# A change to a kernel

A Trainium2 kernel in raw Bass. Each change is traced through the code before it is run; then its result is given, and at the end why.

## The inputs

The reference program's inputs, by name, type and shape:

~~~text
L0_attn_hidden_states: float32 [8, 256, 256]
L0_attn_Wi: float32 [256, 256]
L0_attn_Wf: float32 [256, 256]
L0_attn_Wg: float32 [256, 256]
L0_attn_g_norm_weight: float32 [256]
L0_attn_Wo: float32 [256, 256]
L0_ffn_gate_w: float32 [8, 256]
L0_ffn_router_bias: float32 [8]
L0_ffn_W1: float32 [8, 256, 176]
L0_ffn_W3: float32 [8, 256, 176]
L0_ffn_W2: float32 [8, 176, 256]
L0_ffn_sw1: float32 [352, 256]
L0_ffn_sw3: float32 [352, 256]
L0_ffn_sw2: float32 [256, 352]
L1_attn_Wq: float32 [256, 256]
L1_attn_bq: float32 [256]
L1_attn_Wk: float32 [256, 256]
L1_attn_bk: float32 [256]
L1_attn_Wv: float32 [256, 256]
L1_attn_bv: float32 [256]
L1_attn_Wo: float32 [256, 256]
L1_attn_bo: float32 [256]
L1_ffn_gate_w: float32 [256, 16]
L1_ffn_expert_bias: float32 [16]
L1_ffn_shared_gate_w: float32 [256, 128]
L1_ffn_shared_up_w: float32 [256, 128]
L1_ffn_shared_down_w: float32 [128, 256]
L1_ffn_experts_gate_up: float32 [16, 256, 256]
L1_ffn_experts_down: float32 [16, 128, 256]
~~~

## The kernel

This version passes the check below. Parts that the changes do not touch are left out, as marked.

~~~python
import numpy as np
import concourse.bass as bass
from concourse import mybir
from contextlib import ExitStack
F32 = mybir.dt.float32
F16 = mybir.dt.float16
I32 = mybir.dt.int32
ALU = mybir.AluOpType
ACT = mybir.ActivationFunctionType
AX = mybir.AxisListType
P = 128
D = 256
KD = D // P
R = 8
SPACE = 2048 + P
B, S = 8, 256
BT = S // P
T = B * S
NTT = T // P
GT = 4
NG = NTT // GT
# ... lines 22 to 24 left out
HD = D // HEADS
# ... lines 26 to 31 left out
        self.E, self.H, self.SH = experts, hidden, shared
        self.TILES = (2 * T + (P - 1) * experts) // P
# ... lines 34 to 36 left out
        self.KS = [min(P, shared - k) for k in range(0, shared, P)]
MOE0 = Moe(8, 176, 352)
MOE1 = Moe(16, 128, 128)
MAXE = 16
Q = 32
def macaron_kernel(nc, a, out):
    ctx = ExitStack()
    with ctx:
# ... lines 45 to 48 left out
        X = sb("X", [P, NTT, D])
        XT = sb("XT", [P, KD, T])
        XN = sb("XN", [P, NTT, D])
        Y2 = sb("Y2", [P, NTT, D])
        ident = sb("ident", [P, P])
        ones = sb("ones", [P, P])
        ones16 = sb("ones16", [P, P], F16)
        before16 = sb("before16", [P, P], F16)
# ... lines 57 to 67 left out
        LAYERS = {}
        for n, m in (("f0", MOE0), ("f1", MOE1)):
            w2 = w2_at[:, :].rearrange("p (k e d) -> p k e d", k=len(m.KH), e=m.E)
            LAYERS[n] = dict(
                m=m,
                router=sb(n + "_router", [P, KD, Q]),
                bias=sb(n + "_bias", [P, m.E]),
# ... lines 75 to 87 left out
        st = sb("st", [P, NTT, 6])
# ... lines 89 to 116 left out
        lgT = c(P)
        f_score = c(NTT * MAXE)
# ... lines 119 to 121 left out
        f_oh = [c(NTT * MAXE), c(NTT * MAXE)]
        f_m16 = c(NG, (GT + 1) * MAXE, dt=F16)
        f_pos = c(GT * MAXE)
        f_carry = [c(MAXE) for _ in range(2)]
# ... lines 126 to 138 left out
        f_ge = c(MAXE)
        f_first = c(1)
        f_list = c(2)
# ... lines 142 to 147 stand in the diff
        hh = [c(176) for _ in range(2)]
        hT = [c(2, P) for _ in range(2)]
        ys = [c(D) for _ in range(R)]
# ... lines 151 to 160 left out
        at = 0
# ... lines 162 to 172 left out
        g_sq = c(2, KD, GW)
        g_gw = [c(GW) for _ in range(KD)]
        g_ms = c(NTT)
# ... lines 176 to 181 stand in the diff
        pm = [c(2, S) for _ in range(2)]
        pT = [c(2, S) for _ in range(2)]
        fT = c(2, KD, S)
# ... lines 185 to 188 left out
        bank = [ctx.enter_context(nc.psum_tensor(f"bank{i}", [P, 512], F32)) for i in range(8)]
        x_rows = nc.dram_tensor("slot_rows", (MAXE * SPACE, D), F32, kind="Internal").ap()
        y_slots = nc.dram_tensor("result_slots", (MOE1.TILES * P, D), F32, kind="Internal").ap()
        y_rows = {n: nc.dram_tensor(n + "_result_rows", (2 * T + L["m"].TILES * P, D), F32, kind="Internal").ap()
# ... lines 193 to 198 left out
        for n in ("f0", "h", "f1", "a"):
            if n in LAYERS:
                L = LAYERS[n]
# ... lines 202 to 220 left out
        def loaded(eng, name):
            eng.wait_ge(*loads[name])
# ... lines 223 to 240 left out
        def stage(number, kind, prev):
# ... lines 242 to 249 left out
            if mixes:
                m = LAYERS[kind]["m"]
                nk, tiles = len(m.KS), m.TILES
# ... lines 253 to 264 left out
            else:
                totals |= dict(q_psum=B, q=B * KD, k_psum=B, k=B * KD, v_psum=B, v=B, s_psum=B * KD,
                               f_psum=B * KD, fT=B * KD, o_psum=B, bo=NG, exp=B * 2 * HEADS, pm=B * 2 * HEADS)
                totals |= {k: B * HEADS for k in ("mx", "nm", "ri", "pT_psum")}
                totals |= dict(pT0=B * KD, pT1=B * KD)
            got = {k: count(k, n) for k, n in totals.items()}
            got |= {k: [count(f"{k}{q}", n) for q, n in enumerate(each)] for k, each in lists.items()}
            got |= dict(kind=kind, prev=prev, mixes=mixes, nd=nd, x_new=count(f"x_new{number % 2}", NTT))
            return got
        stages, prev = [], None
        kinds = ["f0", "h", "f0", "f1", "a", "f1"]
# ... lines 276 to 281 stand in the diff
            if t < nd:
                eng.wait_ge(*s["xn_dve"](nd * g + t + 1))
            else:
# ... lines 285 to 288 left out
        HELD_UP = {len(MOE0.KS): 11, len(MOE1.KS): NG}
# ... lines 290 to 296 left out
        def rounds(eng, tiles, body, more=0, ahead=None):
            ahead = ahead or (lambda j, n: None)
# ... lines 299 to 317 left out
        def _(sp):
            x_dram = a["x"].rearrange("(g t p) d -> g p t d", g=NG, p=P)
            def load_x(g):
                sp.dma_start(X[:, g * GT:(g + 1) * GT, :], x_dram[g]).then_inc(x_in[g], 16)
# ... lines 322 to 325 left out
            sp.wait_ge(routers_set, len(LAYERS))
# ... lines 327 to 334 left out
            for n, s in enumerate(stages):
                if not s["mixes"]:
                    continue
                tiles = LAYERS[s["kind"]]["m"].TILES
                held = {}
                E = LAYERS[s["kind"]]["m"].E
# ... lines 341 to 364 left out
                first = y_rows[s["kind"]][0:T, :].rearrange("(u t p) d -> u p t d", t=2, p=P)
                second = y_rows[s["kind"]][T:2 * T, :].rearrange("(u t p) d -> u p t d", t=2, p=P)
                for u in range(2 * NG):
                    sp.dma_start(XN[:, 2 * u:2 * u + 2, :], first[u]).then_inc(s["y_in"][u].sem, 16)
                    sp.dma_start(Y2[:, 2 * u:2 * u + 2, :], second[u]).then_inc(s["y_in"][u].sem, 16)
# ... lines 370 to 373 left out
            for u in range(2 * NG):
                sp.wait_ge(*last["x_new"](2 * (u + 1)))
                sp.dma_start(out_t[u], X[:, 2 * u:2 * u + 2, :]).then_inc(out_stored, 16)
            sp.wait_ge(out_stored, 16 * 2 * NG)
        @block.gpsimd
        def _(pool):
            for n in LAYERS:
                pool.memset(LAYERS[n]["router"][:, :, :], 0.0).then_inc(routers_set, 1)
# ... lines 382 to 386 left out
            for n, s in enumerate(stages):
                if not s["mixes"]:
                    continue
                tiles = LAYERS[s["kind"]]["m"].TILES
                for g in range(NG):
                    pool.wait_ge(*s["slotted"](g + 1))
# ... lines 393 to 395 left out
                pool.wait_ge(*s["rows"](1))
# ... lines 397 to 399 left out
                follows = stages[n + 1] if n + 1 < len(stages) else None
                if follows and follows["kind"] == "a":
                    pool.wait_ge(*follows["xn_act"](NTT))
                    for g in range(NG):
                        span = slice(GT * g, GT * (g + 1))
                        pool.tensor_tensor(X[:, span, :], X[:, span, :], abo[:, :].unsqueeze(1).broadcast_to((P, GT, D)),
                                           ALU.add).then_inc(follows["bo"].sem, 1)
        @block.scalar
        def _(act):
            act.wait_ge(eps_set, 1)
            act.activation(unused[:, :], epsc[:, :], ACT.Sqrt)
            def stdev(s, g):
                act.wait_ge(*s["aggr"](g + 1))
                act.activation(sd[:, bass.ds(g * GT, GT)], mv[:, bass.ds(g * GT, GT), 1], ACT.Sqrt,
                               bias=epsc[:, :]).then_inc(s["stdev"].sem, 1)
            def normalise(s, g):
                act.wait_ge(*s["shift"](g + 1))
                for i in range(GT * g + s["nd"], GT * (g + 1)):
                    act.activation(XN[:, i, :], X[:, i, :], ACT.Identity, scale=rs[:, i:i + 1],
                                   bias=shift[:, i:i + 1]).then_inc(s["xn_act"].sem, 1)
            def copy_pair(s, g, h, b):
                act.wait_ge(*s["xT_psum"](2 * g + h + 1))
                at = (GT * g + 2 * h) * P
                act.activation(XT[:, :, at:at + 2 * P], bank[b][:, :].rearrange("p (k n) -> p k n", k=KD),
                               ACT.Copy).then_inc(s["xT"].sem, 1)
            def copy_pairs(s, g, banks):
                copy_pair(s, g, 0, banks[0])
                copy_pair(s, g, 1, banks[1])
            def copy_xT(s, g, t, banks=2):
                act.wait_ge(*s["xT_psum"](GT * g + t + 1))
# ... lines 430 to 471 stand in the diff
                    if after(j, 2):
                        act.wait_ge(*s["r_up"](j - 1))
                    act.activation(xsT[q % 2], bank[q % 2][:, 0:D].rearrange("p (k n) -> p k n", k=KD),
                                   ACT.Copy).then_inc(s["r_xT"].sem, 1)
# ... lines 476 to 480 left out
                def y(j, q, r):
# ... lines 482 to 484 left out
                    act.activation(ys[q], bank[6 + q % 2][:, 0:D], ACT.Copy).then_inc(s["r_y"].sem, 1)
# ... lines 486 to 497 left out
            def recurrence(s):
                def first(g):
                    for c in range(KD):
# ... lines 501 to 505 left out
                        act.activation(g_keep[c], f, ACT.Sigmoid).then_inc(s["keep"].sem, 1)
                        act.activation(g_in[c], f, ACT.Sigmoid, scale=-1.0).then_inc(s["in_"].sem, 1)
                        act.wait_ge(*s["i_psum"](n + 1))
                        act.activation(g_si[c], i, ACT.Sigmoid).then_inc(s["si"].sem, 1)
# ... lines 510 to 518 left out
                        act.activation(g_gw[c], gate, ACT.Copy, scale=hnorm[:, c:c + 1]).then_inc(s["gw"].sem, 1)
# ... lines 520 to 522 left out
                def mean_squares(half):
                    act.wait_ge(*s["ms_psum"](2 * half + 2))
                    act.activation(g_ms[:, 2 * GT * half:2 * GT * (half + 1)], bank[1][:, 2 * GT * half:2 * GT * (half + 1)],
                                   ACT.Sqrt, scale=1.0 / D, bias=epsc[:, :]).then_inc(s["ms"].sem, 1)
                def second(g):
                    for c in range(KD):
# ... lines 529 to 532 left out
                        act.activation(g_so[c], g_o[c], ACT.Sigmoid).then_inc(s["so"].sem, 1)
# ... lines 534 to 537 left out
                stdev(s, 1)
                for g in range(NG):
                    first(g)
                    if g + 2 < NG:
                        stdev(s, g + 2)
                    if g == 2:
                        mean_squares(0)
# ... lines 545 to 550 stand in the diff
                        act.activation(qT[:, side, c, :], bank[1][:, c * S:(c + 1) * S], ACT.Identity,
                                       bias=abq[:, c:c + 1]).then_inc(s["q"].sem, 1)
                def keys(b, side):
                    act.wait_ge(*s["k_psum"](b + 1))
                    for c in range(KD):
                        act.activation(kT[:, side, c, :], bank[1][:, c * S:(c + 1) * S], ACT.Identity,
                                       bias=abk[:, c:c + 1]).then_inc(s["k"].sem, 1)
# ... lines 558 to 567 left out
                def copy_pT(b, c):
# ... lines 569 to 571 left out
                    act.activation(pT[0], bank[4][:, :].rearrange("p (k n) -> p k n", k=2),
                                   ACT.Copy).then_inc(s["pT0"].sem, 1)
                def features(b, c, side):
                    act.wait_ge(*s["f_psum"](KD * b + c + 1))
                    act.activation(fT[:, side, c, :], bank[6][:, c * S:(c + 1) * S], ACT.Copy).then_inc(s["fT"].sem, 1)
                def step(b, side):
# ... lines 578 to 585 stand in the diff
                            copy_pair(s, b + 1, c, 0)
                        if c == 0 and b + 1 < B:
# ... lines 588 to 597 stand in the diff
                stdev(s, 1)
                queries(0, 0)
                stdev(s, 2)
                normalise(s, 1)
                copy_pairs(s, 1, (0, 6))
                keys(0, 0)
                stdev(s, 3)
# ... lines 605 to 614 left out
        def _(pe):
            loaded(pe, "const")
            def transpose_x(s, g, t, banks=2):
                i = GT * g + t
                normalised(pe, s, g, t)
                if i >= banks:
                    pe.wait_ge(*s["xT"](i - banks + 1))
# ... lines 622 to 624 left out
            def transpose_pair(s, g, h, b):
                for t in (2 * h, 2 * h + 1):
                    normalised(pe, s, g, t)
                    for k in range(KD):
                        at = k * 2 * P + t % 2 * P
                        last = pe.transpose(bank[b][:, at:at + P], XN[:, GT * g + t, k * P:(k + 1) * P], ident[:, :])
                last.then_inc(s["xT_psum"].sem, 1)
            def transpose_pairs(s, g, banks):
                for h in range(2):
# ... lines 634 to 657 stand in the diff
                    if n >= 2:
                        pe.wait_ge(*s["hid"](n - 1))
                    for w, b in ((L["s1"], 2), (L["s3"], 4)):
                        for k in range(KD):
                            last = pe.matmul(bank[b + n % 2][0:kp, :], w[:, k, c * P:c * P + kp],
                                             XT[:, k, g * GW:(g + 1) * GW], start=(k == 0), stop=(k == KD - 1))
                    last.then_inc(s["up"].sem, 1)
                def shared_down(g):
                    pe.wait_ge(*s["hid"](nk * (g + 1)))
                    for h in range(2):
                        if g >= HELD[s["kind"]] + 2:
                            pe.wait_ge(*s["shared_added"](GT * (g - 2) + 2 * (h + 1)))
                        elif 0 < g < HELD[s["kind"]]:
                            pe.wait_ge(*s["shared_added"](GT * (g - 1) + 2 * (h + 1)))
                        for t in (2 * h, 2 * h + 1):
                            for c, kp in enumerate(m.KS):
                                last = pe.matmul(down_bank(s, g, h)[:, t % 2 * D:(t % 2 + 1) * D],
# ... lines 675 to 695 stand in the diff
                def slot_tokens():
                    pe.wait_ge(*s["marks"](2))
                    pe.wait_ge(*s["r_hT"](MAP_STEP - 2))
                    for k in range(2):
                        for i in range(NTT):
# ... lines 701 to 726 stand in the diff
                    shared_down(0)
                    shared_up(2 * NG + 1)
                    shared_up(2 * NG + 2)
                    shared_down(1)
                else:
                    shared_up(0)
                    shared_up(1)
                    tile_lists()
                    shared_up(2)
                    shared_up(3)
                def xT(j, q, r):
# ... lines 738 to 800 left out
                pe.wait_ge(*s["r_y"](m.TILES))
# ... lines 802 to 805 left out
            def recurrence(s):
# ... lines 807 to 810 left out
                def project(g):
                    pe.wait_ge(*s["xT"](GT * (g + 1)))
# ... lines 813 to 836 left out
                def project_out(g):
                    pe.wait_ge(*s["t"](KD * (g + 1)))
                    for t in range(GT):
                        i = GT * g + t
                        if i >= 2:
                            pe.wait_ge(*s["x_new"](i - 1))
# ... lines 843 to 847 left out
                pe.wait_ge(*s["prev"]["shared_added"](NTT))
# ... lines 849 to 851 left out
                        project_out(g - 2)
                squares(NG - 1)
# ... lines 854 to 859 stand in the diff
                        for k in range(KD):
                            last = pe.matmul(bank[1][:, c * S:(c + 1) * S], aw[w][:, k, c * P:(c + 1) * P],
                                             XT[:, k, b * S:(b + 1) * S], start=(k == 0), stop=(k == KD - 1))
                    last.then_inc(psum.sem, 1)
                def queries(b):
                    pe.wait_ge(*s["xT"](b + 1))
                    if after(b, 1):
                        pe.wait_ge(*s["k"](KD * b))
# ... lines 868 to 873 stand in the diff
                    if after(b, 1):
                        pe.wait_ge(*s["v"](b))
                    if after(b, 3):
                        pe.wait_ge(*s["x_new"](BT * (b - 2)))
                    for t in range(BT):
                        for k in range(KD):
                            last = pe.matmul(bank[7][:, t * D:(t + 1) * D], XT[:, k, (BT * b + t) * P:(BT * b + t + 1) * P],
                                             aw["wv"][:, k, :], start=(k == 0), stop=(k == KD - 1))
                    last.then_inc(s["v_psum"].sem, 1)
                def scores(b, c, side):
                    if c == 0:
                        pe.wait_ge(*s["k"](KD * (b + 1)))
                    if b == 0 and c == 0:
                        pe.wait_ge(*s["prev"]["shared_added"](NTT))
# ... lines 888 to 906 left out
                def features(b, c, side):
# ... lines 908 to 913 left out
                    for k in range(BT):
                        for h in range(2):
                            at = (2 * c + h) * HD
# ... lines 917 to 919 left out
                def project_out(b, side):
# ... lines 921 to 923 left out
                    else:
                        pe.wait_ge(*s["x_new"](BT * b))
# ... lines 926 to 930 left out
                def step(b, side):
                    for c in range(KD):
# ... lines 933 to 940 stand in the diff
                            pe.wait_ge(*s["xT"](2 * (b + 1) + c))
                            transpose_pair(s, b + 1, c, 0)
                        if ahead and c == 0:
                            queries(b + 1)
                            values(b + 1, 1 - side)
                        if ahead and c == 1:
# ... lines 947 to 954 stand in the diff
                keys(0)
                values(0, 0)
                pe.wait_ge(*s["xT"](GT))
                sequences(step)
                step(B, 0)
            for s in stages:
                if s["mixes"]:
                    mixture(s)
# ... lines 963 to 967 left out
        def _(dve):
            def constants():
                loaded(dve, "const")
                for n in LAYERS:
                    below_region(n)
                dve.tensor_scalar(region[:, :], iota[:, 0:MAXE], float(SPACE), None, ALU.mult).then_inc(numbers_set, 1)
                dve.tensor_copy(tokens[:, :], tokens16[:, :]).then_inc(numbers_set, 1)
                dve.wait_ge(numbers_set, 2 + len(LAYERS))
            def below_region(n):
                E = LAYERS[n]["m"].E
                dve.tensor_scalar(below[n][:, :], iota[:, 0:E], float(E), None, ALU.subtract).then_inc(numbers_set, 1)
            def shared_add(s, g):
                for h in range(2):
                    dve.wait_ge(*s["down"](GT * g + 2 * (h + 1)))
                    for t in (2 * h, 2 * h + 1):
                        i = GT * g + t
                        dve.scalar_tensor_tensor(X[:, i, :], down_bank(s, g, h)[:, t % 2 * D:(t % 2 + 1) * D], 0.5, X[:, i, :],
                                                 ALU.mult, ALU.add).then_inc(s["shared_added"].sem, 1)
            def combine(s, g):
# ... lines 987 to 990 left out
                for u in (2 * g, 2 * g + 1):
                    dve.wait_ge(*s["y_in"][u](32))
                    for i in (2 * u, 2 * u + 1):
                        dve.scalar_tensor_tensor(X[:, i, :], XN[:, i, :], wts[:, 0, i:i + 1], X[:, i, :],
                                                 ALU.mult, ALU.add).then_inc(s["combined1"].sem, 1)
                    for i in (2 * u, 2 * u + 1):
                        dve.wait_ge(*s["combined1"](i + 1))
                        dve.scalar_tensor_tensor(X[:, i, :], Y2[:, i, :], wts[:, 1, i:i + 1], X[:, i, :],
                                                 ALU.mult, ALU.add).then_inc(s["x_new"].sem, 1)
            def taken(s, g):
                if s["prev"] is None:
                    dve.wait_ge(x_in[g], 16)
                else:
# ... lines 1004 to 1012 stand in the diff
                last.then_inc(s["aggr"].sem, 1)
            def scales(s, g):
                span = slice(GT * g, GT * (g + 1))
                dve.wait_ge(*s["stdev"](g + 1))
                dve.reciprocal(rs[:, span], sd[:, span]).then_inc(s["rstd"].sem, 1)
                dve.wait_ge(*s["rstd"](g + 1))
                dve.scalar_tensor_tensor(shift[:, span], mv[:, span, 0], -1.0, rs[:, span],
                                         ALU.mult, ALU.mult).then_inc(s["shift"].sem, 1)
            def normalise(s, g):
                for i in range(GT * g, GT * g + s["nd"]):
                    dve.tensor_scalar(XN[:, i, :], X[:, i, :], mv[:, i, 0:1], rs[:, i:i + 1],
                                      ALU.subtract, ALU.mult).then_inc(s["xn_dve"].sem, 1)
            def scale_all(s, g):
                span = slice(GT * g, GT * (g + 1))
                dve.wait_ge(*s["stdev"](g + 1))
# ... lines 1028 to 1034 stand in the diff
                steps = [0]
                def chain(ins):
                    steps[0] += 1
                    ins.then_inc(s["route"].sem, 1)
                    dve.wait_ge(*s["route"](steps[0]))
                def by_expert(ap, g=0):
                    return ap[:, g * GT * E:(g + 1) * GT * E].rearrange("p (t e) -> p t e", e=E)
                def by_expert_all(ap):
                    return ap[:, 0:NTT * E].rearrange("p (t e) -> p t e", e=E)
                sel, tmp, pos = (by_expert(x) for x in (f_sel, f_tmp, f_pos))
                every, score, oh = by_expert_all(f_all), by_expert_all(f_score), [by_expert_all(x) for x in f_oh]
                numbers = below[s["kind"]][:, :].unsqueeze(1).broadcast_to((P, GT, E))
                def over_experts(ap):
# ... lines 1048 to 1062 stand in the diff
                        chain(dve.tensor_tensor(tmp, tmp, numbers, ALU.mult))
                        chain(dve.tensor_reduce(least, tmp, AX.X, ALU.min))
# ... lines 1065 to 1082 stand in the diff
                    tiles_i, tiles_f, cum = f_til[:, 0:E], f_tilf[:, 0:E], f_cum[:, 0:E]
                    ge, eid, first = f_ge[:, 0:E], f_list[:, 0:1], f_first
                    after_tile = tokens[:, 0:1]
                    dve.tensor_copy(f_end[:, 0:E], carry(NG)).then_inc(s["ends"].sem, 1)
                    chain(dve.scalar_tensor_tensor(f_cnt[:, 0:E], carry(NG), float(P - 1), region[:, 0:E], ALU.add, ALU.subtract))
                    chain(dve.tensor_scalar(tiles_i, f_cnt[:, 0:E], 7, None, ALU.arith_shift_right))
                    chain(dve.tensor_copy(tiles_f, tiles_i))
                    chain(dve.tensor_tensor_scan(cum, ones[:, 0:E], tiles_f, 0.0, ALU.mult, ALU.add))
# ... lines 1091 to 1098 left out
                    dve.tensor_scalar(f_list[:, 1:2], first, float(P), None, ALU.mult).then_inc(s["listed"].sem, 1)
                def copy_lists():
                    dve.wait_ge(*s["list_psum"](1))
                    dve.tensor_copy(f_start[0:1, 0:NT], bank[7][0:1, 3 * P:3 * P + NT]).then_inc(s["starts"].sem, 1)
                    dve.tensor_copy(f_eid[0:1, 0:NT], bank[7][0:1, 2 * P:2 * P + NT]).then_inc(s["experts"].sem, 1)
                def weights():
# ... lines 1105 to 1116 left out
                def close_slots():
# ... lines 1118 to 1125 left out
                    dve.scalar_tensor_tensor(si, f_adj.rearrange(flat), float(P), f_slotf.rearrange(flat),
                                             ALU.mult, ALU.add).then_inc(s["closed"].sem, 1)
                    dve.wait_ge(*s["closed"](1))
                def split_slots():
# ... lines 1130 to 1135 left out
                def mark(k, first, end):
# ... lines 1137 to 1145 left out
                    dve.wait_ge(*s["route"](steps[0]))
                    last = dve.tensor_tensor(f_tok16[k][:, first:end, 0:NT], hi,
                                             tokens16[:, first:end].unsqueeze(2).broadcast_to((P, n, NT)), ALU.mult)
                    if end == NTT:
                        last.then_inc(s["marks"].sem, 1)
                def copy_map():
# ... lines 1152 to 1154 left out
                def rows():
                    dve.wait_ge(*s["map_copied"](1))
                    both = f_map[:, :, 0:NT]
                    full, empty, second = f_full[:, 0:NT], f_empty[:, 0:NT], f_second[:, 0:NT]
# ... lines 1159 to 1162 left out
                    dve.tensor_tensor(f_rows[:, 0:NT], full, empty, ALU.add).then_inc(s["rows"].sem, 1)
                def shared_hidden(first, end):
                    for n in range(first, end):
                        g, c = n // nk, n % nk
                        kp = m.KS[c]
                        dve.wait_ge(*s["silu"](n + 1))
                        if n >= HTS:
# ... lines 1170 to 1185 stand in the diff
                            choose(g - 1)
                        if g + 1 < NG:
                            arrive(g + 1)
                        if g:
                            shared_hidden(2 * g - 2, 2 * g)
                            place(g - 1)
                        if g + 1 < NG:
                            finish(g + 1)
# ... lines 1194 to 1200 stand in the diff
                        if g + 1 < NG:
                            finish(g + 1)
                            place(g)
                place(NG - 1)
                tile_lists()
                if nk > 1:
                    shared_hidden(2 * NG, 2 * NG + 1)
# ... lines 1208 to 1253 left out
            def recurrence(s):
# ... lines 1255 to 1282 left out
                def add_out(s, g):
                    for i in range(GT * g, GT * (g + 1)):
                        dve.wait_ge(*s["o_psum"](i + 1))
                        dve.scalar_tensor_tensor(X[:, i, :], bank[6 + i % 2][:, 0:D], g_rms[:, i:i + 1], X[:, i, :],
                                                 ALU.mult, ALU.add).then_inc(s["x_new"].sem, 1)
# ... lines 1288 to 1301 left out
                    back(g)
                output_scales(1)
                add_out(s, NG - 2)
# ... lines 1305 to 1310 stand in the diff
                        dve.wait_ge(*s["f_psum"](KD * (b - 1)))
                    dve.tensor_tensor(vv[:, side], bank[7][:, :].rearrange("p (t d) -> p t d", t=BT),
                                      abv[:, :].unsqueeze(1).broadcast_to((P, BT, D)), ALU.add).then_inc(s["v"].sem, 1)
                def maxima(b, c):
                    dve.wait_ge(*s["s_psum"](KD * b + c + 1))
                    for h in range(2):
                        n = HEADS * b + 2 * c + h
                        dve.tensor_reduce(mx[h], bank[2 + h][:, :].rearrange("p (q n) -> p q n", q=BT),
                                          AX.X, ALU.max).then_inc(s["mx"].sem, 1)
# ... lines 1320 to 1326 left out
                def weights(b, c):
# ... lines 1328 to 1335 left out
                def add_out(b):
                    dve.wait_ge(*s["o_psum"](b + 1))
                    dve.wait_ge(*s["bo"](BT * b // GT + 1))
                    for t in range(BT):
                        x = X[:, BT * b + t, :]
                        dve.tensor_tensor(x, bank[7][:, t * D:(t + 1) * D], x, ALU.add).then_inc(s["x_new"].sem, 1)
                def step(b, side):
                    for c in range(KD):
                        if b < B:
                            maxima(b, c)
                        if c == 0 and b >= 2:
                            add_out(b - 2)
# ... lines 1348 to 1357 stand in the diff
                    taken(s, g)
                    moments(s, g)
                arrive(0)
                scales(s, 0)
                arrive(1)
                arrive(2)
                scales(s, 1)
# ... lines 1365 to 1379 left out
def constants():
    k = np.arange(P)
    return {
        "ident": np.eye(P, dtype=np.float32),
        "ones": np.ones((P, P), np.float32),
        "ones16": np.ones((P, P), np.float16),
        "before16": (k[:, None] < k[None, :]).astype(np.float16),
        "iota": np.broadcast_to(k.astype(np.float32), (P, P)).copy(),
        "tokens16": (1 + k[:, None] + P * np.arange(NTT)[None, :]).astype(np.float16),
        "spare": (2 * T + 1 + k[:, None] + P * np.arange(MOE1.TILES)[None, :]).astype(np.float32),
    }
def kernel(**inputs):
# ... lines 1392 to 1396 left out
    def rows(w):
# ... lines 1398 to 1403 left out
    f0, f1, h, at = "L0_ffn_", "L1_ffn_", "L0_attn_", "L1_attn_"
# ... lines 1405 to 1434 left out
~~~

## The check

Each version is built for the chip and then run in the instruction-level simulator with its race detector on. The run must end, and the outputs must be finite and agree with the reference within bounds. A version can fail by a data race, a semaphore race, a deadlock, NaN or inf, wrong values, a read of memory that it has not written, or a refusal by the build. The simulator fills memory that was never written with NaN and refuses most reads of bytes that still belong to an earlier tile.

## Change 1, to the kernel above

~~~diff
--- before.py
+++ after.py
@@ -142,6 +142,7 @@
         f_eid = c(48, dt=I32)
         f_start = c(48, dt=I32)
         f_end = c(MAXE, dt=I32)
+        tiles_at = c.at
         xs = [c(D) for _ in range(R)]
         xsT = [c(KD, P) for _ in range(2)]
         sg = [c(176) for _ in range(2)]
@@ -176,6 +177,7 @@
         g_rms = c(NTT)
         g_t = c(2, KD, GW)
         c = Carve()
+        c.at = tiles_at
         qT = c(2, KD, S)
         kT = c(2, KD, S)
         vv = c(2, BT, D)
@@ -276,6 +278,18 @@
         for number, kind in enumerate(kinds):
             prev = stage(number, kind, prev)
             stages.append(prev)
+        for s, follows in zip(stages, stages[1:] + [None]):
+            s["next"] = follows
+        EARLY = 2
+        def early(s):
+            return s["prev"] is not None and s["prev"]["kind"] == "a"
+        def logits_bank(s, g):
+            return bank[0 if early(s) and g < EARLY else 6]
+        def scores_bank(s, g):
+            return bank[0][:, P:] if early(s) and g < EARLY else bank[7][:, :]
+        def ripe(b, c):
+            h = 2 * b + c - 6
+            return (h // 4, h % 4) if h >= 0 else (-1, 0)
         out_stored = sem("out_stored")
         def normalised(eng, s, g, t):
             nd = s["nd"]
@@ -430,42 +444,45 @@
                 act.activation(XT[:, :, bass.ds((GT * g + t) * P, P)],
                                bank[t % banks][:, 0:D].rearrange("p (k n) -> p k n", k=KD),
                                ACT.Copy).then_inc(s["xT"].sem, 1)
+            def logits(s, g):
+                act.wait_ge(*s["rl_psum"](g + 1))
+                act.activation(lgT, logits_bank(s, g)[:, 0:P], ACT.Copy).then_inc(s["rl_copied"].sem, 1)
+            def score(s, g):
+                E = LAYERS[s["kind"]]["m"].E
+                act.wait_ge(*s["lg_psum"](g + 1))
+                act.activation(f_score[:, g * GT * E:(g + 1) * GT * E].rearrange("p (t e) -> p t e", e=E),
+                               scores_bank(s, g)[:, 0:P].rearrange("p (t q) -> p t q", q=Q)[:, :, 0:E],
+                               ACT.Sigmoid).then_inc(s["scored"].sem, 1)
             def mixture(s):
                 L = LAYERS[s["kind"]]
                 m = L["m"]
                 nk = len(m.KS)
-                def logits(g):
-                    act.wait_ge(*s["rl_psum"](g + 1))
-                    act.activation(lgT, bank[6][:, 0:P], ACT.Copy).then_inc(s["rl_copied"].sem, 1)
-                def score(g):
-                    act.wait_ge(*s["lg_psum"](g + 1))
-                    act.activation(f_score[:, g * GT * m.E:(g + 1) * GT * m.E].rearrange("p (t e) -> p t e", e=m.E),
-                                   bank[7][:, 0:P].rearrange("p (t q) -> p t q", q=Q)[:, :, 0:m.E],
-                                   ACT.Sigmoid).then_inc(s["scored"].sem, 1)
                 def shared_silu(n):
                     kp = m.KS[n % nk]
                     act.wait_ge(*s["up"](n + 1))
                     if n >= 2:
                         act.wait_ge(*s["hid"](n - 1))
                     act.activation(f_sg[n % 2][0:kp, :], bank[2 + n % 2][0:kp, :], ACT.Silu).then_inc(s["silu"].sem, 1)
-                stdev(s, 0)
-                normalise(s, 0)
-                for g in range(NG):
-                    copy_pairs(s, g, (0, 1))
+                if not early(s):
+                    stdev(s, 0)
+                    normalise(s, 0)
+                for g in range(EARLY if early(s) else 0, NG):
+                    if not (early(s) and g == EARLY):
+                        copy_pairs(s, g, (0, 1))
                     if g and nk > 1:
                         shared_silu(2 * g - 2)
                         shared_silu(2 * g - 1)
-                    logits(g)
+                    logits(s, g)
                     if nk == 1:
-                        score(g)
+                        score(s, g)
                     if g + 1 < NG:
                         stdev(s, g + 1)
                     if nk > 1:
-                        score(g)
+                        score(s, g)
                     if g + 1 < NG:
                         normalise(s, g + 1)
-                early = 2 * NG - 2 if nk > 1 else 0
-                for n in range(early, HELD_UP[nk]):
+                made_already = 2 * NG - 2 if nk > 1 else 0
+                for n in range(made_already, HELD_UP[nk]):
                     shared_silu(n)
                 def xT(j, q, r):
                     act.wait_ge(*s["r_xT_psum"](j + 1))
@@ -545,6 +562,7 @@
                     second(g)
                 mean_squares(1)
             def attention(s):
+                follows = s["next"]
                 def queries(b, side):
                     act.wait_ge(*s["q_psum"](b + 1))
                     for c in range(KD):
@@ -578,8 +596,11 @@
                     for c in range(KD):
                         pb, pc = before(b, c)
                         back = (b or c) and pb < B
+                        g, at = ripe(b, c)
                         if back:
                             copy_pT(pb, pc)
+                        if at == 3 and 0 <= g < EARLY:
+                            logits(follows, g)
                         if b < B:
                             exps(b, c)
                         if b in (1, 2):
@@ -588,10 +609,20 @@
                             queries(b + 1, 1 - side)
                         if c == 1 and b + 1 < B:
                             keys(b + 1, 1 - side)
+                        if at == 2 and 0 <= g <= EARLY:
+                            copy_pair(follows, g, 0, 0)
                         if back:
                             features(pb, pc, side if c else 1 - side)
                         if b < 2 and c == 0:
                             normalise(s, 2 + b)
+                        if at == 0 and 0 <= g <= EARLY:
+                            stdev(follows, g)
+                        if at == 1 and 0 <= g <= EARLY:
+                            normalise(follows, g)
+                        if at == 2 and 0 <= g <= EARLY:
+                            copy_pair(follows, g, 1, 1)
+                        if at == 3 and 0 <= g < EARLY:
+                            score(follows, g)
                 stdev(s, 0)
                 normalise(s, 0)
                 copy_pairs(s, 0, (0, 6))
@@ -634,24 +665,41 @@
                     if g:
                         pe.wait_ge(*s["xT"](2 * (g - 1) + h + 1))
                     transpose_pair(s, g, h, banks[h])
+            def logits(s, g):
+                L = LAYERS[s["kind"]]
+                pe.wait_ge(*s["xT"](2 * (g + 1)))
+                for k in range(KD):
+                    for t in range(GT):
+                        last = pe.matmul(logits_bank(s, g)[t * Q:(t + 1) * Q, 0:P], L["router"][:, k, :],
+                                         XT[:, k, (GT * g + t) * P:(GT * g + t + 1) * P],
+                                         start=(k == 0), stop=(k == KD - 1))
+                last.then_inc(s["rl_psum"].sem, 1)
+            def placed(s, g):
+                pe.wait_ge(*s["slotted"](g))
+                pe.wait_ge(*s["carried"](g))
+            def logits_back(s, g):
+                pe.wait_ge(*s["rl_copied"](g + 1))
+                if early(s) and g == EARLY:
+                    pe.wait_ge(*s["prev"]["x_new"](NTT))
+                if g:
+                    placed(s, g)
+                pe.transpose(scores_bank(s, g)[:, 0:P], lgT, ident[:, :]).then_inc(s["lg_psum"].sem, 1)
+            def positions(s, g):
+                E = LAYERS[s["kind"]]["m"].E
+                pe.wait_ge(*s["both"](g + 1))
+                pos = scores_bank(s, g)[:, P:P + (GT + 1) * E]
+                marks = f_m16[:, g, 0:(GT + 1) * E]
+                pe.matmul(pos, before16[:, :], marks, start=True, stop=False, skip_group_check=True)
+                for i in range(GT):
+                    n = GT - i
+                    last = pe.matmul(pos[:, (i + 1) * E:].rearrange("p (t e) -> p t e", e=E), ones16[:, :],
+                                     marks[:, i * E:(i + 1) * E].unsqueeze(1).broadcast_to((P, n, E)),
+                                     start=False, stop=(i == GT - 1), skip_group_check=True)
+                last.then_inc(s["pos_psum"].sem, 1)
             def mixture(s):
                 L = LAYERS[s["kind"]]
                 m = L["m"]
                 E, nk = m.E, len(m.KS)
-                def logits_back(g):
-                    pe.wait_ge(*s["rl_copied"](g + 1))
-                    if g:
-                        pe.wait_ge(*s["slotted"](g))
-                        pe.wait_ge(*s["carried"](g))
-                    pe.transpose(bank[7][:, 0:P], lgT, ident[:, :]).then_inc(s["lg_psum"].sem, 1)
-                def logits(g):
-                    pe.wait_ge(*s["xT"](2 * (g + 1)))
-                    for k in range(KD):
-                        for t in range(GT):
-                            last = pe.matmul(bank[6][t * Q:(t + 1) * Q, 0:P], L["router"][:, k, :],
-                                             XT[:, k, (GT * g + t) * P:(GT * g + t + 1) * P],
-                                             start=(k == 0), stop=(k == KD - 1))
-                    last.then_inc(s["rl_psum"].sem, 1)
                 def shared_up(n):
                     g, c = n // nk, n % nk
                     kp = m.KS[c]
@@ -675,21 +723,9 @@
                                                  f_HT[0:kp, (g * nk + c) % HTS, t * P:(t + 1) * P],
                                                  L["s2"][0:kp, c, :], start=(c == 0), stop=(c == nk - 1))
                             last.then_inc(s["down"].sem, 1)
-                def positions(g):
-                    pe.wait_ge(*s["both"](g + 1))
-                    pos = bank[7][:, P:P + (GT + 1) * E]
-                    marks = f_m16[:, g, 0:(GT + 1) * E]
-                    pe.matmul(pos, before16[:, :], marks, start=True, stop=False, skip_group_check=True)
-                    for i in range(GT):
-                        n = GT - i
-                        last = pe.matmul(pos[:, (i + 1) * E:].rearrange("p (t e) -> p t e", e=E), ones16[:, :],
-                                         marks[:, i * E:(i + 1) * E].unsqueeze(1).broadcast_to((P, n, E)),
-                                         start=False, stop=(i == GT - 1), skip_group_check=True)
-                    last.then_inc(s["pos_psum"].sem, 1)
                 def tile_lists():
                     pe.wait_ge(*s["listed"](1))
-                    pe.wait_ge(*s["slotted"](NG))
-                    pe.wait_ge(*s["carried"](NG))
+                    placed(s, NG)
                     for k in range(2):
                         last = pe.transpose(bank[7][0:1, (2 + k) * P:(3 + k) * P], f_list[:, k:k + 1], ident[:, :])
                     last.then_inc(s["list_psum"].sem, 1)
@@ -701,26 +737,27 @@
                             last = pe.matmul(map_bank[:, 2 * P + k * m.TILES:2 * P + (k + 1) * m.TILES], f_lo16[k][:, i, :],
                                              f_tok16[k][:, i, 0:m.TILES], start=(i == 0), stop=(i == NTT - 1))
                     last.then_inc(s["map_psum"].sem, 1)
-                for g in range(NG):
-                    transpose_pairs(s, g, (0, 1))
+                for g in range(EARLY if early(s) else 0, NG):
+                    if not (early(s) and g == EARLY):
+                        transpose_pairs(s, g, (0, 1))
                     if g and nk > 1:
                         shared_up(2 * g - 1)
-                        positions(g - 1)
+                        positions(s, g - 1)
                     if g == 0:
                         loaded(pe, s["kind"] + "_router")
-                    logits(g)
+                    logits(s, g)
                     if g == 0:
                         loaded(pe, s["kind"] + "_shared")
                         if s["prev"] is not None and s["prev"]["mixes"]:
                             pe.wait_ge(*s["prev"]["shared_added"](NTT))
                     if nk > 1:
                         shared_up(2 * g)
-                    logits_back(g)
+                    logits_back(s, g)
                     if nk == 1:
-                        positions(g)
+                        positions(s, g)
                 if nk > 1:
                     shared_up(2 * NG - 1)
-                    positions(NG - 1)
+                    positions(s, NG - 1)
                     shared_up(2 * NG)
                     tile_lists()
                     pe.wait_ge(*s["experts"](1))
@@ -854,6 +891,7 @@
                 project_out(NG - 2)
                 project_out(NG - 1)
             def attention(s):
+                follows = s["next"]
                 loaded(pe, "a")
                 def project(b, w, psum):
                     for c in range(KD):
@@ -868,6 +906,9 @@
                     project(b, "wq", s["q_psum"])
                 def keys(b):
                     pe.wait_ge(*s["q"](KD * (b + 1)))
+                    g, at = ripe(b - 1, 1)
+                    if at == 3 and 0 <= g < EARLY:
+                        pe.wait_ge(*follows["xT"](2 * (g + 1)))
                     project(b, "wk", s["k_psum"])
                 def values(b, side):
                     pe.wait_ge(*s["xT"](b + 1))
@@ -933,8 +974,13 @@
                         ahead = b + 1 < B
                         pb, pc = before(b, c)
                         back = (b or c) and pb < B
+                        g, at = ripe(b, c)
                         if b < B:
                             scores(b, c, side)
+                        if at == 3 and 0 <= g < EARLY:
+                            logits(follows, g)
+                        if at == 1 and 0 < g <= EARLY:
+                            positions(follows, g - 1)
                         if back:
                             transpose_weights(pb, pc)
                         if b in (1, 2):
@@ -947,8 +993,19 @@
                             keys(b + 1)
                         if c == 1 and b:
                             project_out(b - 1, 1 - side)
+                        if at == 2 and 0 <= g <= EARLY:
+                            if g:
+                                placed(follows, g)
+                            transpose_pair(follows, g, 0, 0)
                         if back:
                             features(pb, pc, side if c else 1 - side)
+                        if at == 2 and 0 <= g <= EARLY:
+                            pe.wait_ge(*s["q"](KD * min(b + 2, B)))
+                            pe.wait_ge(*s["k"](KD * (min(b, B - 1) + 1)))
+                            transpose_pair(follows, g, 1, 1)
+                        if at == 3 and 0 <= g < EARLY:
+                            logits_back(follows, g)
+                loaded(pe, follows["kind"] + "_router")
                 transpose_pairs(s, 0, (0, 6))
                 queries(0)
                 transpose_pairs(s, 1, (0, 6))
@@ -1004,9 +1061,13 @@
                     if s["prev"]["mixes"]:
                         combine(s["prev"], g)
                     dve.wait_ge(*s["prev"]["x_new"](GT * (g + 1)))
+            def statistics(s, first, end):
+                for i in range(first, end):
+                    dve.bn_stats(st[:, i, :], X[:, i, :]).then_inc(s["stats"].sem, 1)
             def moments(s, g):
-                for i in range(GT * g, GT * (g + 1)):
-                    dve.bn_stats(st[:, i, :], X[:, i, :]).then_inc(s["stats"].sem, 1)
+                statistics(s, GT * g, GT * (g + 1))
+                aggregate(s, g)
+            def aggregate(s, g):
                 for i in range(GT * g, GT * (g + 1)):
                     dve.wait_ge(*s["stats"](i + 1))
                     last = dve.bn_aggr(mv[:, i, :], st[:, i, :])
@@ -1028,7 +1089,7 @@
                 dve.reciprocal(rs[:, span], sd[:, span]).then_inc(s["rstd"].sem, 1)
                 dve.wait_ge(*s["rstd"](g + 1))
                 normalise(s, g)
-            def mixture(s):
+            def routing(s):
                 L = LAYERS[s["kind"]]
                 m = L["m"]
                 E, nk, NT = m.E, len(m.KS), m.TILES
@@ -1048,15 +1109,18 @@
                     return ap.unsqueeze(2).broadcast_to((P, GT, E))
                 def carry(g):
                     return f_carry[g % 2][:, 0:E] if g else region[:, 0:E]
-                def choose(g):
+                def choose(g, first=True, second=True):
                     span = slice(GT * g, GT * (g + 1))
-                    if g == 0:
-                        loaded(dve, s["kind"] + "_router")
-                        chain(dve.memset(f_m16[:, :, GT * E:(GT + 1) * E], 0.0))
-                    dve.wait_ge(*s["scored"](g + 1))
-                    chain(dve.tensor_tensor(sel, by_expert(f_score, g), L["bias"][:, :].unsqueeze(1).broadcast_to((P, GT, E)),
-                                            ALU.add))
+                    if first:
+                        if g == 0:
+                            loaded(dve, s["kind"] + "_router")
+                            chain(dve.memset(f_m16[:, :, GT * E:(GT + 1) * E], 0.0))
+                        dve.wait_ge(*s["scored"](g + 1))
+                        chain(dve.tensor_tensor(sel, by_expert(f_score, g),
+                                                L["bias"][:, :].unsqueeze(1).broadcast_to((P, GT, E)), ALU.add))
                     for k in range(2):
+                        if not (first, second)[k]:
+                            continue
                         top, least, one = f_top[:, k, span], f_sum[:, span], by_expert(f_oh[k], g)
                         chain(dve.tensor_reduce(top, sel, AX.X, ALU.max))
                         chain(dve.tensor_tensor(tmp, sel, over_experts(top), ALU.is_equal))
@@ -1065,18 +1129,19 @@
                         chain(dve.tensor_tensor(one, numbers, over_experts(least), ALU.is_equal))
                         if k == 0:
                             chain(dve.scalar_tensor_tensor(sel, one, -BIG, sel, ALU.mult, ALU.add))
-                    dve.tensor_tensor(f_m16[:, g, 0:GT * E].rearrange("p (t e) -> p t e", e=E), by_expert(f_oh[0], g),
-                                      by_expert(f_oh[1], g), ALU.add).then_inc(s["both"].sem, 1)
+                    if second:
+                        dve.tensor_tensor(f_m16[:, g, 0:GT * E].rearrange("p (t e) -> p t e", e=E), by_expert(f_oh[0], g),
+                                          by_expert(f_oh[1], g), ALU.add).then_inc(s["both"].sem, 1)
                 def place(g):
                     span = slice(GT * g, GT * (g + 1))
                     dve.wait_ge(*s["pos_psum"](g + 1))
-                    ranks = bank[7][:, P:P + GT * E].rearrange("p (t e) -> p t e", e=E)
+                    ranks = scores_bank(s, g)[:, P:P + GT * E].rearrange("p (t e) -> p t e", e=E)
                     chain(dve.tensor_tensor(pos, ranks, carry(g).unsqueeze(1).broadcast_to((P, GT, E)), ALU.add))
                     for k in range(2):
                         chain(dve.tensor_tensor(tmp, by_expert(f_oh[k], g), pos, ALU.mult))
                         chain(dve.tensor_reduce(f_slotf[:, k, span], tmp, AX.X, ALU.add))
                     dve.tensor_copy(slots[:, :, span], f_slotf[:, :, span]).then_inc(s["slotted"].sem, 1)
-                    dve.tensor_tensor(f_carry[(g + 1) % 2][:, 0:E], carry(g), bank[7][:, P + GT * E:P + (GT + 1) * E],
+                    dve.tensor_tensor(f_carry[(g + 1) % 2][:, 0:E], carry(g), scores_bank(s, g)[:, P + GT * E:P + (GT + 1) * E],
                                       ALU.add).then_inc(s["carried"].sem, 1)
                     dve.wait_ge(*s["carried"](g + 1))
                 def tile_lists():
@@ -1170,16 +1235,29 @@
                             dve.wait_ge(*s["down"](GT * ((n - HTS) // nk + 1)))
                         dve.tensor_tensor(f_HT[0:kp, n % HTS, :], f_sg[n % 2][0:kp, :], bank[4 + n % 2][0:kp, :],
                                           ALU.mult).then_inc(s["hid"].sem, 1)
+                return dict(steps=steps, choose=choose, place=place, tile_lists=tile_lists, copy_lists=copy_lists,
+                            weights=weights, close_slots=close_slots, split_slots=split_slots, mark=mark,
+                            copy_map=copy_map, rows=rows, shared_hidden=shared_hidden)
+            ahead = {}
+            def mixture(s):
+                L = LAYERS[s["kind"]]
+                m = L["m"]
+                nk, NT = len(m.KS), m.TILES
+                r = ahead["routing"] if early(s) else routing(s)
+                steps, choose, place, tile_lists, copy_lists = (r[k] for k in ("steps", "choose", "place", "tile_lists", "copy_lists"))
+                weights, close_slots, split_slots, mark = (r[k] for k in ("weights", "close_slots", "split_slots", "mark"))
+                copy_map, rows, shared_hidden = (r[k] for k in ("copy_map", "rows", "shared_hidden"))
                 def arrive(g):
                     taken(s, g)
                     moments(s, g)
                 def finish(g):
                     scales(s, g)
                     normalise(s, g)
-                arrive(0)
-                if s["prev"] is None:
-                    constants()
-                finish(0)
+                if not early(s):
+                    arrive(0)
+                    if s["prev"] is None:
+                        constants()
+                    finish(0)
                 if nk > 1:
                     for g in range(NG):
                         if g:
@@ -1194,7 +1272,7 @@
                     choose(NG - 1)
                     shared_hidden(2 * NG - 2, 2 * NG)
                 else:
-                    for g in range(NG):
+                    for g in range(EARLY if early(s) else 0, NG):
                         if g + 1 < NG:
                             arrive(g + 1)
                         choose(g)
@@ -1305,6 +1383,8 @@
                 add_out(s, NG - 1)
             def attention(s):
                 loaded(dve, "a")
+                follows = s["next"]
+                r = ahead["routing"] = routing(follows)
                 def values(b, side):
                     dve.wait_ge(*s["v_psum"](b + 1))
                     if after(b, 2):
@@ -1348,10 +1428,26 @@
                         if c == 1 and b + 1 < B:
                             values(b + 1, 1 - side)
                         pb, pc = before(b, c)
+                        g, at = ripe(b, c)
+                        if c == 0 and b >= 3 and b % 2 and g <= EARLY:
+                            dve.wait_ge(*s["x_new"](GT * (g + 1)))
+                            statistics(follows, GT * g + 2, GT * (g + 1))
+                            aggregate(follows, g)
+                        elif c == 0 and b >= 2 and g + 1 <= EARLY:
+                            dve.wait_ge(*s["x_new"](GT * (g + 1) + 2))
+                            statistics(follows, GT * (g + 1), GT * (g + 1) + 2)
                         if (b or c) and pb < B:
                             copy_pT(pb, pc)
+                        if at == 0 and 0 < g <= EARLY:
+                            r["choose"](g - 1, second=False)
+                        if at == 1 and 0 < g <= EARLY:
+                            r["place"](g - 1)
+                        if at == 1 and 0 <= g <= EARLY:
+                            scales(follows, g)
                         if b < B:
                             weights(b, c)
+                        if at == 0 and 0 < g <= EARLY:
+                            r["choose"](g - 1, first=False)
                     if b == B:
                         add_out(b - 1)
                 def arrive(g):
~~~

### Trace

1. Hunks in order.
- Carve: `tiles_at = c.at` after `f_end`; attention tiles now start there.
- Stages: `s["next"]`, `EARLY = 2`, `early`, `logits_bank`, `scores_bank`, `ripe`.
- ACT: `logits` and `score` hoisted; an early mixture starts at g=2; the attention step gains `stdev`, `normalise`, `copy_pair`, `logits`, `score` for `follows` (banks 0, 1).
- PE: `logits`, `placed`, `logits_back`, `positions` hoisted; `keys` gains an xT wait; the step gains transposes in banks 0 and 1.
- DVE: `moments` split into `statistics` and `aggregate`; `mixture` split by `routing`; `choose` halved; the step gains statistics, choose, place, scales.

2. `ripe` by hand: (3,0)->(0,0), (3,1)->(0,1), (4,0)->(0,2), (4,1)->(0,3), (5,0)->(1,0), (6,0)->(1,2), (7,0)->(2,0), (7,1)->(2,1), (8,0)->(2,2), (8,1)->(2,3). Below b=3 it gives (-1,0). The follower is f1, with `KS` of length 1, so nk=1.

3. Are the statistics taken from finished X? `add_out(b-2)` in (b,0) brings x_new to 2(b-1). At b=2, g=-1: wait 2, tiles 0-1. At b=3: wait 4, tiles 2-3, aggregate 0. At b=4: wait 6, reached 6. At b=7: wait 12, reached 12, tiles 10-11, aggregate 2. At b=8, g+1=3 is excluded. Tiles 0 to 11 are each covered once, and group 3 comes from `arrive(3)` in the mixture at g=2.

4. Can the chain for g=0 stall? ACT `stdev` ends (3,0); DVE `scales` in (3,1) meets it before `weights`; ACT `normalise` ends (3,1). PE (4,0) transposes pair 0 after `queries(5)` and `values(5)`. `values(5)` wants x_new(6), which DVE makes at the head of (4,0) from `project_out(2)` in (3,1). ACT (4,0) does `queries(5)`, `copy_pair` into XT, then `features`, which PE issues after pair 0. Pair 1 follows on both engines. No circle.

5. Bank 1 against q and k. Before pair 1 at b=4, PE waits q(12), which is `queries(5)` on ACT in (4,0), and k(10), which is `keys(4)` in (3,1). At b=6 the waits are q(16) and k(14); at b=8, q(16) and k(16). The next PE write of bank 1 is `keys(5)`: `ripe(4,1)` is (0,3), so it waits `follows["xT"](2)`. `keys(7)` gets `ripe(6,1)`=(1,3) and xT(4). `keys(0)` gets (-1,0), no wait. Both directions are held.

6. Bank 0. Attention's last use is the pair copied on ACT in (2,1). Does PE know of that copy at (4,0)? `normalised(pe, follows, 0, t)` can wait on an ACT activation issued in (3,1), and the Trainium skill's PSUM page states that the ScalarE queue is strict FIFO. Covered.

7. Bank 0 contents for g=0: logits in columns 0:128 after xT(2), scores in 128:256 after rl_copied(1), positions in 256:336 (80 columns) after both(1). Both(1) follows scored(1), so ACT has read the scores. `place(0)` reads 256:336 in DVE (5,1). The next whole-bank write is (6,0), behind `placed(follows,1)`: slotted(1), carried(1). For g=2 at (8,0), `placed(2)` covers `place(1)` in (7,1).

8. Start flags: `positions` clears the bits of bank 0 with `start=True`, as the PSUM page says for a whole bank. Do any partial sums stand open there? Logits closed at k=1 and transposes do not accumulate, so none do.

9. Routing deadlock trial for g=0. PE (4,1): scores, logits, transpose_weights, keys, project_out, features, logits_back. ACT (4,1): copy_pT, logits, exps, keys, features, score. DVE (5,0): first choose half waits scored(1), weights, second half raises both(1). PE (5,1) positions, then DVE (5,1) place(0). PE (5,1) needs only DVE's (5,0) for both(1). At g=1 the same with (6,1), (7,0), (7,1). The split `choose` keeps `sel` live between halves, and attention's `weights` has its own tiles.

10. Handover. PE mixture starts at g=2 with no transpose; logits waits xT(6), made at (8,0), and writes bank 6. The last reader of bank 6 is ACT's copy to fT for (7,1); `project_out(7)` in PE (8,1) consumes fT, though its wait lines are left out. `logits_back(2)` goes to bank 7 behind prev x_new(16) and `placed(2)`. g=3 transposes into banks 0 and 1 wait xT(5) and xT(6). The skipped `loaded` waits of `f1` were met at stage 3 or at attention's head.

11. Shared tiles. XT group 0 is overwritten at b=4, when sequences 0 and 1 are projected; PE's transposes follow those matmuls in issue order. XN group g was transposed by b=2. lgT is rewritten at (6,1) after ACT met lg_psum(1). lgT, f_score, f_oh, f_m16, f_pos and f_carry are carved before `tiles_at`, so attention tiles miss them; f_slotf, f_sel and f_tmp are on lines left out.

12. Do counts mix stages? Attention's own xT (8 pairs) and xn_act (16) are all issued by b=2, before the follower's first increments on those counters. Pool's wait on attention's xn_act(16) cannot be met early.

13. DVE share. The attention step calls `scales(follows, g)` and no DVE `normalise`. If f1's `nd` were above 0, PE would wait for xn_dve forever. The definition of `nd` is left out; the printed lines do not show it nonzero for f1. The question stays open.

14. Space: attention tiles now lie above the routing tiles. Both totals and the arena size are left out, so no sum can be formed. Whether left-out DVE mixture lines use `E` or `chain`, now local to `routing`, cannot be seen either.

15. Weighing: every printed ordering closes. The riskiest new access is the follower's pair in bank 1 between q and k projections, closed by the q/k waits and by `pe.wait_ge(*follows["xT"](2 * (g + 1)))` in `keys`. The residual risks are a hang through `nd` and a refusal for space, neither shown. A pass is expected.

Verdict before the run: it passes the check (chance of passing: 70 in 100).

### Result

The version passed the check. It also gave the right result on a Trainium2 chip.

## Why change 1 passed

A near version failed with a data race:

~~~text
PsumBankConflict: PSUM bank conflict (core 0): PE WRITE(bank7) and the earlier DVE READ(bank7) both use PSUM bank 7, partitions 0-31, and nothing orders them: the earlier instruction is DVE instruction #1483 and engine PE is only synchronized with DVE instructions through #1481.
Prior Instruction I-15546 : DVE TensorTensor out=[dt.float32@X_set+3840:[[4096, 128], [1, 256]]] in=[dt.float32@bank7_set+256:[[512, 128], [1, 256]], dt.float32@X_set+3840:[[4096, 128], [1, 256]]] op=AluOpType.add  update:S[x_new0]++1
[cut]
~~~

From that version to this one:

~~~diff
--- before.py
+++ after.py
@@ -680,4 +680,6 @@
             def logits_back(s, g):
                 pe.wait_ge(*s["rl_copied"](g + 1))
+                if early(s) and g == EARLY:
+                    pe.wait_ge(*s["prev"]["x_new"](NTT))
                 if g:
                     placed(s, g)
~~~

The easiest place to break is the handover in `logits_back` at g = `EARLY` = 2. `scores_bank` leaves bank 0 there and returns bank 7, where attention still keeps its output. `placed(s, 2)` waits only for `slotted` and `carried` of 2, which `place(1)` raises in DVE step (7,1). `add_out(7)` runs later, at the end of DVE step 8, and reads `bank[7]` for tiles 14 and 15.

The line `pe.wait_ge(*s["prev"]["x_new"](NTT))` makes PE wait for 16 increments, the last being tile 15's add, so the transpose follows every such read.

The near version lacks it. The message's DVE read is `bank7_set+256` with `X_set+3840`; 3840 / 256 = 15, so it is `add_out` with t = 1. PE knew DVE only through #1481, not #1483. The PE write is not printed by id; it is likely the transpose into columns 0 to 127.

The read covers columns 256 to 511, so the columns are disjoint. The rule in the message is by bank and partitions. The Trainium skill's PSUM page agrees: two engines in one bank and quadrant collide even at different addresses. The near version was not run on a chip.

The trace in hindsight. The forecast was right. Step 10 decided it: "`logits_back(2)` goes to bank 7 behind prev x_new(16) and `placed(2)`". It names the protecting line but does not show that `placed(2)` alone is too early, and step 15 ranks bank 1 as riskier. The recounts of `ripe`, the x_new waits 2 to 12, q 12/16/16, k 10/14/16 and columns 256:336 hold.

Step 6 leaned on the left-out body of `normalised`, step 10 on left-out `project_out` waits, and steps 11, 13 and 14 on left-out carves, `nd` and space. The pass settles the doubts in 13 and 14: in the simulator there is no hang over `xn_dve`, and the build accepts the space and names.

To carry over. When work of the next stage is moved into the current one and switches PSUM banks partway, check that the first write to the old bank waits for the current stage's last read there, even at other columns; waits on the moved work's own progress may end earlier.
